# Two-block catch-up for joining user tiles: block schedule, bias ring, bias staging and TensorE loop structure

A Trainium2 kernel in raw Bass, reviewed for correctness before it was run.

## The reference

~~~python
import numpy as np
import jax
import jax.numpy as jnp
def _softmax(x, axis=-1):
    return jax.nn.softmax(x, axis=axis)
def _gelu(x):
    return jax.nn.gelu(x, approximate=True)
def _silu(x):
    return jax.nn.silu(x)
def _sigmoid(x):
    return jax.nn.sigmoid(x)
def _layernorm(x, axis=-1, eps=1e-05):
    m = jnp.mean(x, axis=axis, keepdims=True)
    v = jnp.var(x, axis=axis, keepdims=True)
    return (x - m) / jnp.sqrt(v + eps)
def _scatter_add(tgt, idx, src, axis=0):
    return tgt.at[idx].add(src)
def _segment_sum(src, seg, n):
    return jax.ops.segment_sum(src, seg, n)
kernel_name = 'mk_rec_standalone_d1_rec_r8_a6f00c'
def setup_inputs(seed: int=0):
    np.random.seed(seed)
    _w = jnp.asarray
    def _rec_inputs():
        import jax
        import jax.numpy as jnp
        _rk = jax.random.key(seed)
        r_sequence_ids = jax.random.randint(jax.random.fold_in(_rk, 1), (1024, 200), 35, 109962, jnp.int32)
        return r_sequence_ids
    r_sequence_ids = _rec_inputs()
    def _L0_rec_setup():
        import jax, jax.numpy as jnp
        import numpy as np
        N_ITEMS = 12500
        HIDDEN = 512
        BATCH = 64
        SEQ = 200
        key = jax.random.key(seed)
        k1, k2, k3 = jax.random.split(key, 3)
        sequence_ids = jax.random.randint(k1, (BATCH, SEQ), 0, 13750, dtype=jnp.int64 if jax.config.jax_enable_x64 else jnp.int32)
        emb_table = jax.random.normal(k2, (N_ITEMS, HIDDEN), dtype=jnp.float32) * 0.02
        proj_w = jax.random.normal(k3, (HIDDEN, N_ITEMS), dtype=jnp.float32) * 0.02
        proj_b = jnp.zeros((N_ITEMS,), dtype=jnp.float32)
        return {'sequence_ids': sequence_ids, 'emb_table': emb_table, 'proj_w': proj_w, 'proj_b': proj_b}
    _L0_rec_all = _L0_rec_setup()
    _L0_rec_in = {k: v for k, v in _L0_rec_all.items() if k in ('emb_table', 'proj_w', 'proj_b')}
    del _L0_rec_all
    return {'r_sequence_ids': r_sequence_ids, 'L0_rec_emb_table': _L0_rec_in['emb_table'], 'L0_rec_proj_w': _L0_rec_in['proj_w'], 'L0_rec_proj_b': _L0_rec_in['proj_b']}
def reference(r_sequence_ids, L0_rec_emb_table, L0_rec_proj_w, L0_rec_proj_b):
    import jax
    import jax.numpy as jnp
    def _L0_rec_ref(sequence_ids, emb_table, proj_w, proj_b):
        import jax, jax.numpy as jnp
        import numpy as np
        N_ITEMS = 12500
        HIDDEN = 512
        BATCH = 64
        SEQ = 200
        valid = sequence_ids < emb_table.shape[0]
        safe_ids = jnp.where(valid, sequence_ids, 0)
        seq_emb = emb_table[safe_ids]
        seq_emb = seq_emb * valid[..., None].astype(seq_emb.dtype)
        denom = jnp.maximum(valid.sum(axis=1, keepdims=True).astype(seq_emb.dtype), 1.0)
        user_repr = seq_emb.sum(axis=1) / denom
        logits = user_repr @ proj_w + proj_b
        return logits
    y = _L0_rec_ref(r_sequence_ids, L0_rec_emb_table, L0_rec_proj_w, L0_rec_proj_b)
    return y
_drawn_inputs = setup_inputs
def setup_inputs(seed=0):
    import zlib
    import numpy as np
    out = dict(_drawn_inputs(seed))
    spreads = {'L0_rec_proj_b': (0.0, 0.1)}
    factors = {'L0_rec_emb_table': 2.918, 'L0_rec_proj_w': 2.914}
    for name, (base, spread) in spreads.items():
        noise = np.random.default_rng([zlib.crc32(name.encode()), seed]).standard_normal(out[name].shape)
        drawn = base * np.exp(spread * noise) if base else spread * noise
        out[name] = jnp.asarray(drawn.astype(out[name].dtype))
    for name, factor in factors.items():
        out[name] = (out[name] * factor).astype(out[name].dtype)
    return out
~~~

## The kernel before

This version passed the check below.

~~~python
import concourse.bass as bass
from concourse import mybir
from contextlib import ExitStack
def mean_embedding_projection(nc, ids, table, proj, bias, out, FAST=36,
                              JOIN=(0, 5, 10, 15, 20, 24, 29, 33)):
    F32, F32R, BF16 = mybir.dt.float32, mybir.dt.float32r, mybir.dt.bfloat16
    I32, U32 = mybir.dt.int32, mybir.dt.uint32
    ALU, ACT, AX = mybir.AluOpType, mybir.ActivationFunctionType, mybir.AxisListType
    P = 128
    USERS, SEQ = ids.shape
    ITEMS, HID = table.shape
    TILES = USERS // P
    K = HID // P
    TOP = 8
    BW = 500
    NB = ITEMS // BW
    CH = 4
    BACK = 2
    TURNS = TOP // BACK
    LISTED = -(-FAST // TOP) * TOP
    PARTS = FAST // CH
    CHUNKS = PARTS * TILES
    SORT_AT = (2, 3, 4, 5, 6)
    CATCH = 0
    BLOCKS = JOIN[-1] - CATCH + NB
    RAW, SPLIT, BIAS, STAGE, ROWS, LISTS = 2, 4, 3, 2, 4, 2
    POOL_TILES = 4
    BANKS = 6
    LEAD_W = SPLIT + RAW - 1
    LEAD_BIAS = 2
    PART_AT = (0, 32, 64)
    BIAS_ROWS = PART_AT[-1] + NB
    LEAD_LOW = SPLIT - 1
    HIGH_AFTER, LOW_AFTER, BIAS_AFTER = (5, 7), (4, 6), (2, 3)
    MORE = -(-(SEQ - FAST) // TOP)
    AGAIN = LISTED - FAST
    KEY_OPS = 4
    SORT_OPS = KEY_OPS + 2 * (LISTED // TOP)
    assert NB <= PART_AT[1] and BIAS_ROWS <= P
    assert len(SORT_AT) == LISTED // TOP and CH == 4 and PARTS >= 3 and NB * BW == ITEMS and PARTS * CH == FAST and TOP % CH == 0 and PARTS * POOL_TILES % ROWS == 0
    assert len(JOIN) == TILES and JOIN[0] == 0 and min(y - x for x, y in zip(JOIN, JOIN[1:])) > CATCH and TILES % POOL_TILES == 0 and POOL_TILES % LISTS == 0
    def tiles(q):
        here = [t for t in range(TILES) if JOIN[t] <= q < (JOIN[t] - CATCH if t else 0) + NB]
        return here[0], len(here)
    items, own = [], []
    for q in range(BLOCKS):
        if q in JOIN[1:]:
            items += [(b, JOIN.index(q), 1) for b in range(q - CATCH, q)]
        own.append(len(items))
        items.append((q, *tiles(q)))
    ITEMS_OF = [range(own[q - 1] + 1 if q else 0, own[q] + 1) for q in range(BLOCKS)]
    def after_item(i):
        return sum(n for _, _, n in items[:i + 1])
    def last_use(b):
        return max((i for i, item in enumerate(items) if item[0] == b), default=-1)
    def freed_by(i, behind):
        return [b for b in range(behind - 1, BLOCKS) if last_use(b - behind) == i]
    most_tiles = max(tiles(q)[1] for q in range(BLOCKS))
    def due(q):
        def step(c):
            t, j = divmod(c, PARTS)
            return max(0, JOIN[t - 1] - 2 - (j + 1) * (JOIN[t - 1] - JOIN[t]) // PARTS)
        return [c for c in range(PARTS, CHUNKS) if step(c) == q]
    assert sorted(sum(map(due, range(BLOCKS)), [])) == list(range(PARTS, CHUNKS))
    def gathered(c):
        return CH * (c // ROWS + 1)
    w_view = proj.rearrange("(k p) n -> p k n", p=P)
    out_view = out.rearrange("(m p) n -> p m n", p=P)
    ids_view = ids.rearrange("(m p) s -> p m s", p=P)
    bias_view = bias.rearrange("(b n) -> b n", n=BW)
    ctx = ExitStack()
    with ctx:
        def sb(name, shape, dt):
            return ctx.enter_context(nc.sbuf_tensor(name, shape, dt))
        def sem(name):
            return ctx.enter_context(nc.semaphore(name))
        ids_sb = sb("ids_sb", [P, TILES, SEQ], I32)
        shift = sb("shift", [P, SEQ], F32)
        key = sb("key", [P, SEQ], F32)
        top = sb("top", [P, LISTED], F32)
        index = sb("index", [P, LISTS, LISTED], U32)
        count = sb("count", [P, TILES], F32)
        count1 = sb("count1", [P, TILES], F32)
        inv_count = sb("inv_count", [P, TILES], F32)
        limit = sb("limit", [P, MORE], I32)
        over = sb("over", [P, TILES, MORE], F32)
        ones = sb("ones", [P, 1], F32)
        zero = sb("zero", [P, 1], F32)
        hit = sb("hit", [1, TILES, MORE], F32)
        rounds_f = sb("rounds_f", [1, 2 * TILES], F32)
        need = sb("need", [1, 2 * TILES], I32)
        rows = sb("rows", [P, ROWS, CH, HID], F32)
        sums = sb("sums", [P, CH, HID], F32)
        total = sb("total", [P, HID], F32)
        mean = sb("mean", [P, HID], F32)
        ident = sb("ident", [P, P], F32)
        mean_hi = sb("mean_hi", [P, TILES, K * P], F32R)
        mean_lo = sb("mean_lo", [P, TILES, K * P], F32R)
        fb_key = sb("fb_key", [P, SEQ + AGAIN], F32)
        fb_top = sb("fb_top", [P, TOP], F32)
        fb_index = sb("fb_index", [P, TOP], U32)
        fb_rows = sb("fb_rows", [P, BACK + 1, HID], F32)
        w_raw = sb("w_raw", [P, RAW, K, BW], F32)
        w_hi = sb("w_hi", [P, SPLIT, K, BW], F32R)
        w_lo = sb("w_lo", [P, SPLIT, K, BW], F32R)
        bias_raw = sb("bias_raw", [BIAS_ROWS, BW], F32)
        bias_parts = sb("bias_parts", [BIAS_ROWS, BW], BF16)
        pick = sb("pick", [BIAS_ROWS, NB], BF16)
        bias_sb = sb("bias_sb", [P, BIAS, BW], F32)
        stage = sb("stage", [P, STAGE, most_tiles, BW], F32)
        valid = stage[:, 0].rearrange("p m n -> p (m n)")[:, 0:TILES * SEQ].rearrange("p (t s) -> p t s", t=TILES)
        acc = ctx.enter_context(nc.psum_tensor("acc", [P, BANKS, 512], F32))
        turned = ctx.enter_context(nc.psum_tensor("turned", [P, K * P], F32))
        overs = turned[0:1]
        spread = ctx.enter_context(nc.psum_tensor("spread", [P, 512], F32))
        s_ids0 = sem("first_ids_loaded")
        s_ids = sem("ids_loaded")
        s_const = sem("constants_set")
        s_ident = sem("identity_built")
        s_sort = sem("sort_steps")
        s_index = sem("index_ready")
        s_count = sem("count_steps")
        s_overs = sem("overs_summed")
        s_need = sem("needs_ready")
        s_zeroed = sem("chunks_zeroed")
        s_rows = [sem(f"rows_gathered{i}") for i in range(ROWS)]
        s_summed = sem("chunks_summed")
        s_folded = sem("sums_folded")
        s_mean = sem("means_ready")
        s_turned = sem("means_turned")
        s_mean_hi = sem("mean_hi_ready")
        s_mean_lo = sem("mean_lo_ready")
        s_fb = [sem(f"branch_steps{t}") for t in range(TILES)]
        s_fb_go = sem("branch_index_ready")
        s_fb_rows = sem("branch_rows_gathered")
        s_pool_passed = sem("pool_passed")
        s_dve_passed = sem("dve_passed")
        s_raw = [sem(f"w_loaded{i}") for i in range(RAW)]
        s_bias_zero = sem("bias_rows_zeroed")
        s_bias_raw = sem("bias_loaded")
        s_bias_hi = sem("bias_high_ready")
        s_bias_parts = sem("bias_split_steps")
        s_pick = sem("pick_steps")
        s_spread = sem("bias_spread")
        s_bias = sem("bias_ready")
        s_w_hi = sem("w_hi_ready")
        s_w_lo = sem("w_lo_ready")
        s_product = sem("products_done")
        s_moved = sem("banks_freed")
        s_stored = [sem(f"stored{i}") for i in range(STAGE)]
        block = ctx.enter_context(nc.Block())
        def further(engine, t):
            return (engine.value_load(need[0:1, bass.ds(t + TILES, 1)], min_val=0, max_val=MORE),
                    engine.value_load(need[0:1, bass.ds(t, 1)], min_val=0, max_val=MORE * TILES))
        @block.sync
        def _(sp):
            def load_w(q):
                if q >= RAW:
                    sp.wait_ge(s_w_lo, q - RAW + 1)
                sp.dma_start(w_raw[:, q % RAW], w_view[:, :, bass.ts(q % NB, BW)]).then_inc(s_raw[q % RAW], 16)
            sp.dma_start(ids_sb[:, 0], ids_view[:, 0]).then_inc(s_ids0, 16)
            sp.dma_start(ids_sb[:, 1:], ids_view[:, 1:]).then_inc(s_ids, 16)
            sp.wait_ge(s_bias_zero, 1)
            for at in PART_AT:
                sp.dma_start(bias_raw[at:at + NB], bias_view).then_inc(s_bias_raw, 16)
            for q in range(LEAD_W):
                load_w(q)
            for i, (q, first, n) in enumerate(items):
                for b in freed_by(i - 1, SPLIT + RAW):
                    load_w(b)
                sp.wait_ge(s_moved, BANKS + after_item(i))
                sp.dma_start(out_view[:, first:first + n, bass.ts(q % NB, BW)],
                             stage[:, i % STAGE, 0:n]).then_inc(s_stored[i % STAGE], 16)
            for i in range(STAGE):
                sp.wait_ge(s_stored[i], 16 * len(range(i, len(items), STAGE)))
        @block.gpsimd
        def _(pool):
            def alone():
                pool.sem_inc(s_pool_passed, 1)
            pool.memset(ident[:], 0.0).then_inc(s_ident, 1)
            pool.wait_ge(s_ident, 1)
            pool.affine_select(out=ident[:], in_=ident[:], compare_op=ALU.not_equal, fill=1.0, base=0,
                               pattern=[[-1, P]], channel_multiplier=1).then_inc(s_ident, 1)
            pool.iota(limit[:], pattern=[[TOP, MORE]], base=FAST, channel_multiplier=0).then_inc(s_ident, 1)
            def gather(dst, column):
                return pool.indirect_dma_start(
                    out=dst, out_offset=None, in_=table,
                    in_offset=bass.IndirectOffsetOnAxis(ap=column, axis=0),
                    bounds_check=ITEMS - 1, oob_is_err=False)
            with pool.Fori(0, TILES // POOL_TILES) as i:
                for tt in range(POOL_TILES):
                    t = POOL_TILES * i + tt
                    for j in range(PARTS):
                        buf = (PARTS * tt + j) % ROWS
                        if CH * j % TOP == 0:
                            pool.wait_ge(s_index, LISTED // TOP * t + (CH * j // TOP + 1))
                        pool.wait_ge(s_zeroed, PARTS * t + (j + 1))
                        alone()
                        for c in range(CH):
                            gather(rows[:, buf, c, :], index[:, tt % LISTS, CH * j + c:CH * j + c + 1]).then_inc(
                                s_rows[buf], 16)
                    pool.wait_ge(s_need, 1)
                    rounds, rounds_before = further(pool, t)
                    with pool.If(rounds > 0):
                        with pool.Fori(0, rounds) as r:
                            for turn in range(TURNS):
                                pool.wait_ge(s_fb_go, TURNS * (rounds_before + r) + (turn + 1))
                                alone()
                                for c in range(BACK):
                                    gather(fb_rows[:, c, :], fb_index[:, BACK * turn + c:BACK * turn + c + 1]).then_inc(
                                        s_fb_rows, 16)
        @block.scalar
        def _(act):
            def clear(c):
                if c >= ROWS:
                    act.wait_ge(s_summed, c - ROWS + 1)
                nc.scalar.activation(rows[:, c % ROWS].rearrange("p c d -> p (c d)"),
                                     zero[:, 0:1].to_broadcast([P, CH * HID]), ACT.Copy).then_inc(s_zeroed, 1)
            def w_high(q):
                if q >= SPLIT:
                    act.wait_ge(s_product, after_item(last_use(q - SPLIT)))
                act.wait_ge(s_raw[q % RAW], 16 * (q // RAW + 1))
                nc.scalar.activation(w_hi[:, q % SPLIT], w_raw[:, q % RAW], ACT.Copy).then_inc(s_w_hi, 1)
            def mean_high(t):
                act.wait_ge(s_turned, t + 1)
                nc.scalar.activation(mean_hi[:, t], turned[:], ACT.Copy).then_inc(s_mean_hi, 1)
            def bias_copy(q):
                act.wait_ge(s_spread, q + 1)
                if q >= BIAS:
                    act.wait_ge(s_moved, BANKS + after_item(last_use(q - BIAS)))
                nc.scalar.activation(bias_sb[:, q % BIAS], spread[:, 0:BW], ACT.Copy).then_inc(s_bias, 1)
            act.wait_ge(s_const, 1)
            for c in range(ROWS):
                clear(c)
            act.wait_ge(s_bias_raw, 16 * len(PART_AT))
            nc.scalar.activation(bias_parts[:], bias_raw[:], ACT.Copy).then_inc(s_bias_hi, 1)
            for q in range(RAW):
                w_high(q)
            for c in range(PARTS):
                clear(c + ROWS)
                if c in BIAS_AFTER:
                    bias_copy(BIAS_AFTER.index(c))
                if c in HIGH_AFTER:
                    w_high(RAW + HIGH_AFTER.index(c))
            mean_high(0)
            for q in range(BLOCKS):
                if q + LEAD_BIAS < BLOCKS:
                    bias_copy(q + LEAD_BIAS)
                for c in due(q):
                    if c + ROWS < CHUNKS:
                        clear(c + ROWS)
                for i in ITEMS_OF[q]:
                    for b in freed_by(i, SPLIT):
                        w_high(b)
                if q + 2 in JOIN:
                    mean_high(JOIN.index(q + 2))
        @block.vector
        def _(dve):
            def alone():
                dve.sem_inc(s_dve_passed, 1)
            def keys(dst, t, step, at):
                dve.tensor_scalar(shift[:], ids_sb[:, t], 0.0, float(ITEMS), ALU.is_lt, ALU.mult).then_inc(step, 1)
                dve.wait_ge(step, at + 1)
                dve.tensor_tensor(dst, shift[:], ids_sb[:, t], ALU.add).then_inc(step, 1)
                dve.wait_ge(step, at + 2)
                dve.tensor_scalar(dst, dst, 0.0, -1.0, ALU.max, ALU.mult).then_inc(step, 1)
                dve.wait_ge(step, at + 3)
                dve.tensor_scalar(dst, dst, float(ITEMS), 0.0, ALU.add, ALU.max).then_inc(step, 1)
                dve.wait_ge(step, at + 4)
            def sort(t, rounds=range(LISTED // TOP)):
                at = SORT_OPS * t
                if 0 in rounds:
                    keys(key[:], t, s_sort, at)
                for r in rounds:
                    eight = top[:, TOP * r:TOP * (r + 1)]
                    dve.max(eight, key[:]).then_inc(s_sort, 1)
                    dve.wait_ge(s_sort, at + KEY_OPS + 2 * r + 1)
                    dve.tensor_scalar(index[:, t % LISTS, TOP * r:TOP * (r + 1)], eight, -1.0, float(ITEMS),
                                      ALU.mult, ALU.add).then_inc(s_index, 1)
                    dve.match_replace(key[:], eight, key[:], -1.0).then_inc(s_sort, 1)
                    dve.wait_ge(s_sort, at + KEY_OPS + 2 * r + 2)
            def add_further(t):
                rounds, rounds_before = further(dve, t)
                with dve.If(rounds > 0):
                    keys(fb_key[:, 0:SEQ], t, s_fb[t], 0)
                    at = KEY_OPS
                    for r in range(LISTED // TOP):
                        dve.max(fb_top[:], fb_key[:, 0:SEQ]).then_inc(s_fb[t], 1)
                        dve.wait_ge(s_fb[t], at + 2 * r + 1)
                        dve.match_replace(fb_key[:, 0:SEQ], fb_top[:], fb_key[:, 0:SEQ], -1.0).then_inc(s_fb[t], 1)
                        dve.wait_ge(s_fb[t], at + 2 * r + 2)
                    at += 2 * (LISTED // TOP) + 1
                    dve.tensor_copy(fb_key[:, SEQ:], fb_top[:, TOP - AGAIN:]).then_inc(s_fb[t], 1)
                    dve.wait_ge(s_fb[t], at)
                    per_round = 2 * TURNS + 2
                    with dve.Fori(0, rounds) as r:
                        step = per_round * r + at
                        dve.max(fb_top[:], fb_key[:]).then_inc(s_fb[t], 1)
                        dve.wait_ge(s_fb[t], step + 1)
                        alone()
                        dve.match_replace(fb_key[:], fb_top[:], fb_key[:], -1.0).then_inc(s_fb[t], 1)
                        dve.tensor_scalar(fb_index[:], fb_top[:], -1.0, float(ITEMS), ALU.mult, ALU.add)
                        for turn in range(TURNS):
                            dve.memset(fb_rows[:, 0:BACK, :], 0.0).then_inc(s_fb_go, 1)
                            done = TURNS * (rounds_before + r) + (turn + 1)
                            dve.wait_ge(s_fb_rows, 16 * BACK * done)
                            dve.tensor_reduce(fb_rows[:, BACK, :],
                                              fb_rows[:, 0:BACK, :].rearrange("p c d -> p d c"),
                                              AX.X, ALU.add).then_inc(s_fb[t], 1)
                            dve.wait_ge(s_fb[t], step + (2 + 2 * turn + 1))
                            dve.tensor_tensor(sums[:, 0, :], sums[:, 0, :], fb_rows[:, BACK, :], ALU.add).then_inc(s_fb[t], 1)
                            dve.wait_ge(s_fb[t], step + (2 + 2 * turn + 2))
                            alone()
            def add_chunk(c):
                t, j = divmod(c, PARTS)
                if j == 0:
                    return
                if j == 1:
                    dve.wait_ge(s_rows[(c - 1) % ROWS], 16 * gathered(c - 1))
                else:
                    dve.wait_ge(s_summed, c)
                if j == PARTS - 1:
                    add_further(t)
                dve.wait_ge(s_rows[c % ROWS], 16 * gathered(c))
                dve.tensor_tensor(sums[:], rows[:, (c - 1) % ROWS] if j == 1 else sums[:], rows[:, c % ROWS],
                                  ALU.add).then_inc(s_summed, 2 if j == 1 else 1)
                if j == PARTS - 1:
                    half = CH // 2
                    dve.wait_ge(s_summed, c + 1)
                    dve.tensor_tensor(sums[:, 0:half], sums[:, 0:half], sums[:, half:], ALU.add).then_inc(s_folded, 1)
                    dve.wait_ge(s_folded, 2 * t + 1)
                    dve.tensor_tensor(total[:], sums[:, 0], sums[:, 1], ALU.add).then_inc(s_folded, 1)
            def mean_of(t):
                dve.wait_ge(s_folded, 2 * (t + 1))
                dve.tensor_scalar(mean[:], total[:], inv_count[:, t:t + 1], None, ALU.mult).then_inc(s_mean, 1)
            def mean_low(t):
                dve.wait_ge(s_mean_hi, t + 1)
                dve.tensor_tensor(mean_lo[:, t], turned[:], mean_hi[:, t].bitcast(F32), ALU.subtract).then_inc(
                    s_mean_lo, 1)
            def w_low(q):
                dve.wait_ge(s_w_hi, q + 1)
                dve.tensor_tensor(w_lo[:, q % SPLIT], w_raw[:, q % RAW], w_hi[:, q % SPLIT].bitcast(F32),
                                  ALU.subtract).then_inc(s_w_lo, 1)
            def move_out(i):
                q, _, n = items[i]
                dve.wait_ge(s_bias, q + 1)
                if i >= STAGE:
                    dve.wait_ge(s_stored[i % STAGE], 16 * (i // STAGE))
                for m in range(n):
                    r = after_item(i) - n + m
                    dve.wait_ge(s_product, r + 1)
                    dve.tensor_tensor(stage[:, i % STAGE, m], acc[:, r % BANKS, 0:BW],
                                      bias_sb[:, q % BIAS], ALU.add).then_inc(s_moved, 1)
            dve.memset(zero[:], 0.0).then_inc(s_const, 1)
            dve.memset(bias_raw[:], 0.0).then_inc(s_bias_zero, 1)
            dve.memset(ones[:], 1.0).then_inc(s_moved, BANKS)
            dve.wait_ge(s_ids0, 16)
            sort(0)
            dve.wait_ge(s_ids, 16)
            dve.tensor_scalar(valid, ids_sb[:], float(ITEMS), None, ALU.is_lt).then_inc(s_count, 1)
            dve.wait_ge(s_count, 1)
            dve.tensor_reduce(count[:], valid, AX.X, ALU.add).then_inc(s_count, 1)
            dve.wait_ge(s_count, 2)
            dve.wait_ge(s_ident, 3)
            dve.tensor_tensor(over[:], count[:].rearrange("p (t o) -> p t o", o=1).to_broadcast([P, TILES, MORE]),
                              limit[:].rearrange("p (o r) -> p o r", o=1).to_broadcast([P, TILES, MORE]),
                              ALU.is_gt).then_inc(s_count, 1)
            dve.tensor_scalar(count1[:], count[:], 1.0, None, ALU.max).then_inc(s_count, 1)
            dve.wait_ge(s_count, 4)
            dve.reciprocal(inv_count[:], count1[:]).then_inc(s_count, 1)
            dve.wait_ge(s_ident, 2)
            low, lowest = (slice(at, at + NB) for at in PART_AT[1:])
            dve.tensor_tensor(pick[:], ident[0:BIAS_ROWS, 0:NB], ident[0:BIAS_ROWS, low], ALU.add).then_inc(s_pick, 1)
            dve.wait_ge(s_pick, 1)
            dve.tensor_tensor(pick[:], pick[:], ident[0:BIAS_ROWS, lowest], ALU.add).then_inc(s_pick, 1)
            dve.wait_ge(s_bias_hi, 1)
            dve.tensor_tensor(bias_parts[low], bias_raw[low], bias_parts[low], ALU.subtract)
            dve.tensor_tensor(bias_raw[lowest], bias_raw[lowest], bias_parts[lowest], ALU.subtract).then_inc(s_bias_parts, 1)
            dve.wait_ge(s_bias_parts, 1)
            dve.tensor_copy(bias_parts[lowest], bias_raw[lowest]).then_inc(s_bias_parts, 1)
            dve.wait_ge(s_bias_parts, 2)
            dve.tensor_tensor(bias_parts[lowest], bias_raw[lowest], bias_parts[lowest], ALU.subtract).then_inc(
                s_bias_parts, 1)
            for c in range(PARTS):
                add_chunk(c)
                if c == 2:
                    sort(1)
                if c == 3:
                    dve.wait_ge(s_count, 5)
                    dve.wait_ge(s_overs, 1)
                    dve.tensor_scalar(hit[:].rearrange("o t r -> o (t r)"), overs[0:1, 0:TILES * MORE], 1.0, None,
                                      ALU.min).then_inc(s_count, 1)
                    dve.wait_ge(s_count, 6)
                    dve.memset(rounds_f[:, 0:1], 0.0)
                    for t in range(1, TILES):
                        dve.tensor_reduce(rounds_f[:, t:t + 1], hit[:, 0:t].rearrange("o t r -> o (t r)"), AX.X, ALU.add)
                    dve.tensor_reduce(rounds_f[:, TILES:], hit[:], AX.X, ALU.add).then_inc(s_count, 1)
                    dve.wait_ge(s_count, 7)
                    dve.tensor_copy(need[:], rounds_f[:]).then_inc(s_need, 1)
                    dve.wait_ge(s_need, 1)
                if c in LOW_AFTER:
                    w_low(LOW_AFTER.index(c))
            mean_of(0)
            mean_low(0)
            for q in range(len(LOW_AFTER), LEAD_LOW):
                w_low(q)
            for q in range(BLOCKS):
                for c in due(q):
                    add_chunk(c)
                    if c // PARTS + 1 < TILES:
                        sort(c // PARTS + 1, [r for r in range(LISTED // TOP) if c % PARTS == SORT_AT[r]])
                if q + 2 in JOIN:
                    mean_of(JOIN.index(q + 2))
                for i in ITEMS_OF[q]:
                    for b in freed_by(i - 1, SPLIT):
                        w_low(b)
                    move_out(i)
                if q + 2 in JOIN:
                    mean_low(JOIN.index(q + 2))
        @block.tensor
        def _(pe):
            def turn(t):
                pe.wait_ge(s_mean, t + 1)
                if t:
                    pe.wait_ge(s_mean_lo, t)
                for k in range(K):
                    last = nc.tensor.transpose(turned[:, k * P:(k + 1) * P], mean[:, k * P:(k + 1) * P], ident[:])
                last.then_inc(s_turned, 1)
            def spread_bias(q, j):
                if q:
                    pe.wait_ge(s_bias, j + q)
                block = (j + q) % NB
                nc.tensor.matmul(spread[:, 0:BW], pick[:, bass.ds(block, 1)].to_broadcast([BIAS_ROWS, P]), bias_parts[:],
                                 start=True, stop=True).then_inc(s_spread, 1)
            def products(i, j):
                q, first, n = items[i]
                if i == own[q] and q + LEAD_BIAS < BLOCKS:
                    spread_bias(q + LEAD_BIAS, j)
                pe.wait_ge(s_w_lo, j + (q + 1))
                buf = (j + q) % SPLIT
                for m in range(n):
                    r = j * n + (after_item(i) - n + m)
                    pe.wait_ge(s_moved, r + 1)
                    bank = acc[:, bass.ds(r % BANKS, 1), 0:BW].rearrange("p o n -> p (o n)")
                    for k in range(K):
                        hi, lo = (x[:, first + m, k * P:(k + 1) * P] for x in (mean_hi, mean_lo))
                        high, low = (x[:, bass.ds(buf, 1), k].rearrange("p o n -> p (o n)") for x in (w_hi, w_lo))
                        nc.tensor.matmul(bank, hi, high, start=k == 0, stop=False)
                        nc.tensor.matmul(bank, hi, low, start=False, stop=False)
                        last = nc.tensor.matmul(bank, lo, high, start=False, stop=k == K - 1)
                    last.then_inc(s_product, 1)
            pe.wait_ge(s_count, 3)
            pe.wait_ge(s_moved, BANKS)
            nc.tensor.matmul(overs[0:1, 0:TILES * MORE], ones[:], over[:].rearrange("p t r -> p (t r)"),
                             start=True, stop=True).then_inc(s_overs, 1)
            pe.wait_ge(s_pick, 2)
            pe.wait_ge(s_bias_parts, 3)
            for q in range(LEAD_BIAS):
                spread_bias(q, 0)
            pe.wait_ge(s_ident, 2)
            turn(0)
            q = 0
            while q < BLOCKS:
                first, n = tiles(q)
                pe.wait_ge(s_mean_lo, first + n)
                if q + 1 in JOIN:
                    turn(JOIN.index(q + 1))
                for i in ITEMS_OF[q][:-1]:
                    products(i, 0)
                run = 1
                while q + run < BLOCKS and tiles(q + run) == (first, n) and q + run + 1 not in JOIN \
                        and q + run != BLOCKS - LEAD_BIAS:
                    run += 1
                if run > 1:
                    with pe.Fori(0, run) as j:
                        products(own[q], j)
                else:
                    products(own[q], 0)
                q += run
_INS = ["r_sequence_ids", "L0_rec_emb_table", "L0_rec_proj_w", "L0_rec_proj_b"]
def kernel(**inputs):
    import numpy as _np
    import concourse.bacc as _bacc
    from concourse import mybir as _mybir
    from concourse.bass_utils import run_bass_kernel_spmd as _run
    nc = _bacc.Bacc("TRN2", target_bir_lowering=False, num_devices=1)
    arrays, args = {}, []
    for name in _INS:
        a = _np.ascontiguousarray(inputs[name])
        arrays[f"in_{name}_dram"] = a
        args.append(nc.dram_tensor(f"in_{name}_dram", a.shape, _mybir.dt.from_np(a.dtype), kind="ExternalInput").ap())
    shape = (arrays["in_r_sequence_ids_dram"].shape[0], arrays["in_L0_rec_proj_w_dram"].shape[1])
    args.append(nc.dram_tensor("out_0_dram", shape, _mybir.dt.float32, kind="ExternalOutput").ap())
    mean_embedding_projection(nc, *args)
    r = _run(nc, [arrays], core_ids=[0])
    return r.results[0]["out_0_dram"]
~~~

## The change

The projection walks 25 column blocks cyclically while user tiles join as their means become ready. Setting `CATCH` to 2 lets a joining tile first multiply the two preceding weight blocks, which are still resident, so the walk shrinks from 58 blocks to 56. The bias ring grows to five slots to keep the caught-up blocks' bias alive, and the raw bias moves into the idle second output stage to make room. On joining blocks TensorE broadcasts the next bias before the catch-up products, and those blocks stay outside the hardware loops.

~~~diff
--- before.py
+++ after.py
@@ -20,11 +20,11 @@
     LISTED = -(-FAST // TOP) * TOP
     PARTS = FAST // CH
     CHUNKS = PARTS * TILES
     SORT_AT = (2, 3, 4, 5, 6)
-    CATCH = 0
+    CATCH = 2
     BLOCKS = JOIN[-1] - CATCH + NB
-    RAW, SPLIT, BIAS, STAGE, ROWS, LISTS = 2, 4, 3, 2, 4, 2
+    RAW, SPLIT, BIAS, STAGE, ROWS, LISTS = 2, 4, 5, 2, 4, 2
     POOL_TILES = 4
     BANKS = 6
     LEAD_W = SPLIT + RAW - 1
     LEAD_BIAS = 2
@@ -102,14 +102,14 @@
         fb_rows = sb("fb_rows", [P, BACK + 1, HID], F32)
         w_raw = sb("w_raw", [P, RAW, K, BW], F32)
         w_hi = sb("w_hi", [P, SPLIT, K, BW], F32R)
         w_lo = sb("w_lo", [P, SPLIT, K, BW], F32R)
-        bias_raw = sb("bias_raw", [BIAS_ROWS, BW], F32)
         bias_parts = sb("bias_parts", [BIAS_ROWS, BW], BF16)
         pick = sb("pick", [BIAS_ROWS, NB], BF16)
         bias_sb = sb("bias_sb", [P, BIAS, BW], F32)
         stage = sb("stage", [P, STAGE, most_tiles, BW], F32)
         valid = stage[:, 0].rearrange("p m n -> p (m n)")[:, 0:TILES * SEQ].rearrange("p (t s) -> p t s", t=TILES)
+        bias_raw = stage[0:BIAS_ROWS, 1, 0]
         acc = ctx.enter_context(nc.psum_tensor("acc", [P, BANKS, 512], F32))
         turned = ctx.enter_context(nc.psum_tensor("turned", [P, K * P], F32))
         overs = turned[0:1]
         spread = ctx.enter_context(nc.psum_tensor("spread", [P, 512], F32))
@@ -433,9 +433,9 @@
                 nc.tensor.matmul(spread[:, 0:BW], pick[:, bass.ds(block, 1)].to_broadcast([BIAS_ROWS, P]), bias_parts[:],
                                  start=True, stop=True).then_inc(s_spread, 1)
             def products(i, j):
                 q, first, n = items[i]
-                if i == own[q] and q + LEAD_BIAS < BLOCKS:
+                if i == own[q] and len(ITEMS_OF[q]) == 1 and q + LEAD_BIAS < BLOCKS:
                     spread_bias(q + LEAD_BIAS, j)
                 pe.wait_ge(s_w_lo, j + (q + 1))
                 buf = (j + q) % SPLIT
                 for m in range(n):
@@ -464,12 +464,14 @@
                 first, n = tiles(q)
                 pe.wait_ge(s_mean_lo, first + n)
                 if q + 1 in JOIN:
                     turn(JOIN.index(q + 1))
+                if len(ITEMS_OF[q]) > 1:
+                    spread_bias(q + LEAD_BIAS, 0)
                 for i in ITEMS_OF[q][:-1]:
                     products(i, 0)
                 run = 1
-                while q + run < BLOCKS and tiles(q + run) == (first, n) and q + run + 1 not in JOIN \
+                while len(ITEMS_OF[q]) == 1 and q + run < BLOCKS and tiles(q + run) == (first, n) and q + run + 1 not in JOIN \
                         and q + run != BLOCKS - LEAD_BIAS:
                     run += 1
                 if run > 1:
                     with pe.Fori(0, run) as j:
~~~

## The check

The check is the build for the chip, then a run in the instruction-level simulator with its race detector on. The run must end, and the outputs must be finite and agree with the reference within bounds. The ways it can end:

A. it passes
B. a data race: two accesses to the same memory (SBUF, PSUM or DRAM) that nothing orders, a PSUM bank conflict among them
C. a semaphore race: a wait that different increments can meet, or an increment or clear that is not ordered with a wait and can change what the wait sees
D. deadlock or hang: instructions wait on each other for ever, whether the build finds the cycle, the simulator stops, or the run times out
E. NaN or inf turns up in an output or on the way
F. wrong values: finite, but they differ from the reference by more than the check allows
G. a read of memory that was never written or still holds another tile's data, or an access out of bounds
H. the build refuses the kernel: no space, an operand or instruction that the hardware rules do not allow, or a check of the builder such as low-precision accumulation
I. the chip stops the program with an error

## The review, before the run

**Coverage.** `BLOCKS` = 33 − 2 + 25 = 56. Tile t > 0 owns blocks JOIN[t] to JOIN[t]+22 and catches JOIN[t]−2 and JOIN[t]−1, which makes 25 distinct columns. The tiles leave at 25, 28, 33, 38, 43, 47, 52 and 56. The active set is contiguous and `most_tiles` is still 6 (at q=24). Every build assert holds; the smallest join gap, 4, exceeds 2.

**Weight ring, SPLIT=4.** Around q=5 the items are 4:(4,0,1), 5:(3,1,1), 6:(4,1,1) and 7:(5,0,2). So `last_use` of 2, 3, 4, 5 is 2, 5, 6, 7, which is monotone. At the join the slots hold blocks 3, 4, 5 and 6. `w_high(7)` waits for the products of item 5 before it replaces block 3. `w_low(7)` follows through `s_w_hi`.

**Raw ring.** SP issues `load_w(9)` at i=6 and waits for `s_w_lo` ≥ 8. That is `w_low(7)`, which VectorE runs at the same i before `move_out(6)`. No cycle.

**Bias ring, BIAS=5.** At q=J, ScalarE copies bias J+2 over J−3, whose last use was its own block. Bias J+3 replaces J−2 and waits for `s_moved` of the first catch item. Three live blocks plus two ahead make five, so the ring is just large enough.

**Bias broadcast.** Each q issues one `spread_bias(q+2)`: before the catch items on a join, inside `products` otherwise. A joining q never starts a run (`len(ITEMS_OF[q]) == 1`) and never falls inside one, since `tiles` differs there. Runs break at 54, so q=54 and q=55 broadcast nothing. `spread` is rewritten only after `s_bias` ≥ q.

**Deadlock, the place of least trust.** VectorE inside a join needs `w_low(J+2)` between its catch items. ScalarE produces `w_high(J+2)` in the same iteration, after `bias_copy(J+2)` and the clears.
- The bias copy needs the PE broadcast, which now stands before the catch products. It waits only for `bias_copy(J+1)` from ScalarE's iteration J−1.
- A clear following a j=0 chunk waits for the j=1 addition, because j=1 increments `s_summed` by 2. For gap 5 the j=0 chunk is due at J−1 and j=1 at J, where VectorE adds chunks before any item. At J−1 VectorE needs no `w_low` from that ScalarE iteration, because `last_use(J−1)` is a catch item. For gap 4 both chunks are due at J−1.
- Clears due at J wait only for chunks that VectorE adds at the start of J.
- `mean_high(t)` at J−2 needs `turn(t)` at the start of PE's J−1, and `mean_of(t)` precedes the moves of J−2.

No cycle closes. The PE also waits for `s_mean_lo` ≥ first+n before the catch products, so the new tile's mean is ready.

**Raw bias in `stage[0:89, 1, 0]`.** `valid` takes elements 0 to 1599 of slot 0, and slot 1 starts at element 3000. The memset is ordered before the loads by `s_bias_zero`, the loads before ScalarE's read by `s_bias_raw` ≥ 48, and that read before VectorE by `s_bias_hi`. The next writer is `move_out(1)` on VectorE, long after VectorE's own last read, with intervening waits on its later instructions. The 89 rows are zeroed first, so the gaps 25–31 and 57–63 are defined. Quadrant starts are unchanged.

**Banks and stores.** `r` counts outputs in item order and `s_moved` ≥ r+1 frees the bank six back. Runs contain consecutive items of equal n. Stage slots go by item index on SP and VectorE alike, and the final store counts use `len(items)`.

**Space.** The named tensors add up to about 210,550 bytes per partition, plus a little padding. The Trainium skill's SBUF page gives about 208 KiB usable (212,992 bytes), so it should fit with about 2 KB to spare. PSUM remains 6+1+1 banks.

**Numerics.** The split products and the three-part bias are unchanged.

A 90%, B 2%, C 1%, D 3%, E 0.5%, F 1%, G 0.5%, H 1.5%, I 0.5%.
Forecast: A.

## The result

The version passed the check.

## An earlier try

An earlier version of this change deadlocked:

~~~text
DeadlockException: Deadlock detected!
simulate(): machine quiescent with 6 timeline(s) still parked — deadlock:
  core 0 I-1422: parked on SemWait { wait: SyncWait { sync_type: semaphore, id: 139, ant_name: Some("bias_spread"), wait_mode: sem_ge_imm, wait_value: Some(9), wait_reg: None }, receive_overhead_ns: 4 }
  core 0 I-2389: parked on SemWait { wait: SyncWait { sync_type: semaphore, id: 141, ant_name: Some("w_hi_ready"), wait_mode: sem_ge_imm, wait_value: Some(11), wait_reg: None }, receive_overhead_ns: 7 }
  core 0 I-2392: parked on DeviceAcquire { device: Engine { engine: DVE, component: WAIT_STAGE }, role: OTHER, parts: DeviceParts { mask: 65535, mode: 0 } }
  core 0 I-4316: parked on SemWait { wait: SyncWait { sync_type: semaphore, id: 116, ant_name: Some("means_ready"), wait_mode: sem_ge_imm, wait_value: Some(3), wait_reg: None }, receive_overhead_ns: 12 }
  core 0 I-954: parked on SemWait { wait: SyncWait { sync_type: semaphore, id: 109, ant_name: Some("chunks_zeroed"), wait_mode: sem_ge_reg, wait_value: None, wait_reg: Some("Pool_tmp_951") }, receive_overhead_ns: 8 }
[cut]
~~~

From that version to this one:

~~~diff
--- before.py
+++ after.py
@@ -470,7 +470,7 @@
                 for i in ITEMS_OF[q][:-1]:
                     products(i, 0)
                 run = 1
-                while q + run < BLOCKS and tiles(q + run) == (first, n) and q + run + 1 not in JOIN \
+                while len(ITEMS_OF[q]) == 1 and q + run < BLOCKS and tiles(q + run) == (first, n) and q + run + 1 not in JOIN \
                         and q + run != BLOCKS - LEAD_BIAS:
                     run += 1
                 if run > 1:
~~~

## Which parts matter

Each of these was run through the same check:

- the change without its part at lines 24 to 26 (from `CATCH = 0`) of the kernel before: passed the check
- the change without its part at lines 106 to 106 (from `bias_raw = sb("bias_raw", [BIAS_ROWS, BW], F32)`) of the kernel before: passed the check

## Why

**The broadcast count, which the earlier try decides.** `spread_bias` must run once for each of the 56 blocks. Two run before the walk, and each q from 0 to 53 issues one for q+2. `bias_copy(q)` counts them with `act.wait_ge(s_spread, q + 1)`.

A joining q issues its broadcast before the catch products. `products` is therefore barred from repeating it by `len(ITEMS_OF[q]) == 1`. That test looks at the q that starts a run, and a hardware loop emits `products(own[q], j)` once for all its trips. So a run that starts at a joining block has no broadcast in any trip.

The earlier version had the guard in `products` but not in the `while`. At q=5 the tiles are (0, 2) and stay so through q=9, and the `while` stops at 9 because 10 is in `JOIN`. One loop therefore covered q=5 to 8, and the broadcasts of blocks 8, 9 and 10 were never emitted. By then 8 had run: blocks 0 and 1, blocks 2 to 6 at q=0 to 4, and block 7 at the join.

The positions in code order match the tool text:
- ScalarE, trip q=6: `bias_copy(8)` stands first and needs `bias_spread` 9. `w_high(10)` stands later in that trip.
- VectorE, trip q=7: `w_low(10)` needs `w_hi_ready` 11. `mean_of(2)` stands in trip q=8.
- TensorE, q=9: `turn(2)` needs `means_ready` 3. Its next broadcast stands after that.

So ScalarE waits for TensorE, TensorE for VectorE and VectorE for ScalarE. GPSIMD is parked on `chunks_zeroed`, which ScalarE's clears raise. The sixth timeline is cut from the text.

With the guard in the `while`, q=5 runs alone and the loop over q=6 to 8 carries the broadcasts of 8, 9 and 10. That one line turned the deadlock into a pass.

**The bias ring.** Five slots let the bias of the caught blocks J−2 and J−1 stay while that of J, J+1 and J+2 is copied. `act.wait_ge(s_moved, BANKS + after_item(last_use(q - BIAS)))` guards each reuse, and `last_use` includes the catch items.

With `CATCH = 2` and three slots, ScalarE in trip q=4 would hold `bias_copy(6)` until item 5, the catch of block 3, had been moved out. On TensorE at q=5, `spread_bias(7)` stands before that product and waits for `s_bias` 7, which `bias_copy(6)` raises. By this reading that is a deadlock (not run).

**The weight rings.** At the first join the four split slots hold blocks 3 to 6. `w_high(7)` waits for the product of item 5 before replacing block 3. `load_w(9)` waits for `w_low(7)`, which VectorE issues before `move_out(6)`.

**Raw bias in the stage.** `bias_raw` lies in slot 1 and `valid` in slot 0. The first output written over it is that of `move_out(1)`, which waits on `s_product`. TensorE issues products only after `pe.wait_ge(s_bias_parts, 3)`, and VectorE's last read of `bias_raw` makes the third increment. Placing it in slot 0 would have set the bias loads against `valid` (not run).

**Runs with a part left out.** Taking out the constants restores `CATCH = 0` and `BIAS = 3` together. Every `ITEMS_OF[q]` then has one entry, so the TensorE edits are inert and the stage alias alone passes. Keeping the old `bias_raw` allocation leaves 2,000 unused bytes per partition, because the later line rebinds the name. That also passed, so the named tensors fit at about 212,550 bytes.

**Not settled.** No run has `CATCH = 2` with a smaller bias ring, a separate `bias_raw` in use with `CATCH = 2`, or the broadcast left after the catch products.

## On a chip

Nothing shown ran on a chip, so speed and the float32r split's accuracy there stay open. The Trainium skill's VectorE page describes a hang that can arise when two SBUF inputs of one instruction start in different quadrants and a later Vector instruction follows with no wait between them. By the code, the slices of `bias_raw` and `bias_parts` still start together at partition 32 or 64 after the move.

## The review in hindsight

The forecast of A was right. The deciding step was "A joining q never starts a run (`len(ITEMS_OF[q]) == 1`) and never falls inside one", because the earlier try lacked exactly that test in the `while` and deadlocked.

The review closed this in one line and gave its least trust to the waits of ScalarE and VectorE inside a join. It did not show what the guard prevents. Counting `s_spread` to 8 after q=5 and asking who raises 9 would have shown that this line carries the change.

The argument for `bias_raw` was also loose. The phrase "with intervening waits on its later instructions" names no wait, whereas the order runs through `s_bias_parts` 3 on TensorE and `s_product` on VectorE.

The space estimate agrees with the run that kept the old allocation. That run also shows that moving the raw bias "to make room" was not needed for the kernel to fit.

## What to carry to other kernels

When an instruction moves out of a shared loop body for special trips, check how the trips are grouped into hardware loops. A build-time condition tested on the first trip decides for every trip of the loop. Count the producer's increments over the whole walk against the consumer's waits, and continue past the first special trip: here the count stopped at 8 and the next wait asked for 9. Check that the guard in the body and the guard on the grouping agree.
